# A change to a kernel

A Trainium2 kernel in Tile for eight cores. Each change is traced through the code before it is run; then its result is given, and at the end why.

## The inputs

From the reference program:

~~~python
kernel_name = 'mk_adj_preln_d1_adj_512_b7adfb'
_drawn_inputs = setup_float32
def setup_float32(seed: int = 0):
    np.random.seed(seed)
    _w = jnp.asarray
    def _rec_inputs():
        import jax
        import jax.numpy as jnp
        _gk = jax.random.key(0)
        x = -0.0002928 + 1 * jax.random.normal(jax.random.fold_in(_gk, 1), (2708, 512), jnp.float32)
        _a = jax.random.bernoulli(jax.random.fold_in(_gk, 2), 0.0118168, (2708, 2708))
        _a = jnp.logical_or(_a, jnp.swapaxes(_a, -1, -2))
        _a = jnp.logical_or(_a, jnp.eye(2708, dtype=bool))
        _af = _a.astype(jnp.float32)
        _af = _af * jax.random.uniform(jax.random.fold_in(_gk, 3), (2708, 2708), jnp.float32, 0.05, 1)
        adj = _af
        return x, adj
    x, adj = _rec_inputs()
    def _L0_gnn_setup():
        import jax, jax.numpy as jnp
        import numpy as np
        N, NFEAT, NHID = (8192, 512, 1024)
        def _gc(x, adj, W, b):
            return adj @ (x @ W) + b
        key = jax.random.key(0)
        ks = jax.random.split(key, 8)
        def glorot(k, shape):
            bound = 1.0 / np.sqrt(shape[0])
            return jax.random.uniform(k, shape, jnp.float32, -bound, bound)
        return {'x': jax.random.normal(ks[0], (N, NFEAT), jnp.float32), 'adj': jax.random.uniform(ks[1], (N, N), jnp.float32), 'W1': glorot(ks[2], (NFEAT, NHID)), 'b1': glorot(ks[3], (NHID,)), 'W2': glorot(ks[4], (NHID, NHID)), 'b2': glorot(ks[5], (NHID,)), 'W3': glorot(ks[6], (NHID, NFEAT)), 'b3': glorot(ks[7], (NFEAT,))}
    _L0_gnn_all = _L0_gnn_setup()
    _L0_gnn_in = {k: v for k, v in _L0_gnn_all.items() if k in ('W1', 'b1', 'W2', 'b2', 'W3', 'b3', )}
    del _L0_gnn_all
    return {
        "x": x,
        "adj": adj,
        "L0_gnn_W1": _L0_gnn_in["W1"],
        "L0_gnn_b1": _L0_gnn_in["b1"],
        "L0_gnn_W2": _L0_gnn_in["W2"],
        "L0_gnn_b2": _L0_gnn_in["b2"],
        "L0_gnn_W3": _L0_gnn_in["W3"],
        "L0_gnn_b3": _L0_gnn_in["b3"],
    }
def setup_float32(seed=0):
    import zlib
    import numpy as np
    out = dict(_drawn_inputs(seed))
    spreads = {}
    factors = {'L0_gnn_b1': 29.652, 'L0_gnn_b2': 200.0, 'L0_gnn_b3': 200.0}
    for name, (base, spread) in spreads.items():
        noise = np.random.default_rng([zlib.crc32(name.encode()), seed]).standard_normal(out[name].shape)
        drawn = base * np.exp(spread * noise) if base else spread * noise
        out[name] = jnp.asarray(drawn.astype(out[name].dtype))
    for name, factor in factors.items():
        out[name] = (out[name] * factor).astype(out[name].dtype)
    return out
def setup_inputs():
    return {k: jnp.asarray(v).astype(jnp.bfloat16) for k, v in setup_float32(0).items()}
~~~

## The kernel

This version passes the check below.

~~~python
from concourse import bass, mybir
from concourse.libnrt import PhysicalAddress
from concourse.masks import make_identity
from concourse.replica_groups import get_dma_mask_from_physical, logical_to_physical_core_id
F32 = mybir.dt.float32
BF = mybir.dt.bfloat16
ACT = mybir.ActivationFunctionType
ALU = mybir.AluOpType
ET = mybir.EngineType
N = 2708
D = 512
H = 1024
R = 8
S = 339
CW = 84
CLAST = N - CW
ROWS = 256 + CW
def input_shard_spec():
    return {}
def kernel(tc, ins, outs):
    nc = tc.nc
    x, adj = ins["x"], ins["adj"]
    W1, W2, W3 = ins["L0_gnn_W1"], ins["L0_gnn_W2"], ins["L0_gnn_W3"]
    b1, b2, b3 = ins["L0_gnn_b1"], ins["L0_gnn_b2"], ins["L0_gnn_b3"]
    out = outs[0]
    groups = [list(range(R))]
    from contextlib import ExitStack
    with ExitStack() as es:
        big = es.enter_context(tc.sbuf_pool(name="big", bufs=1))
        esA = es.enter_context(ExitStack())
        ps = es.enter_context(tc.psum_pool(name="ps", bufs=4))
        pst = es.enter_context(tc.psum_pool(name="pst", bufs=4))
        hbg = big.tile([128, R, D], BF, name="hbg")
        hcg = big.tile([112, 6, D], BF, name="hcg")
        y2g = [big.tile([128, R, 2, 256], BF, name=f"y2g{c}") for c in range(4)]
        y2gc = [big.tile([112, 6, 256], BF, name=f"y2gc{c}") for c in range(4)]
        y3g = big.tile([128, R, 2, D], BF, name="y3g")
        y3gc = big.tile([112, 6, D], BF, name="y3gc")
        og = [big.tile([128 if t < 2 else CW, R, D], BF, name=f"og{t}") for t in range(3)]
        ident = big.tile([128, 128], BF, name="ident")
        adjT = big.tile([128, 16, ROWS], BF, name="adjT")
        adjTc = big.tile([112, 6, ROWS], BF, name="adjTc")
        w1 = big.tile([128, 4, H], BF, name="w1")
        w2 = big.tile([128, 8, H], BF, name="w2")
        bb = big.tile([16, 128], BF, name="bb")
        bT = big.tile([128, 16], F32, name="bT")
        xo = big.tile([128, 3, D], BF, name="xo")
        z1T = big.tile([128, 4, ROWS], BF, name="z1T")
        h1T = big.tile([128, 8, ROWS], BF, name="h1T")
        h2T = big.tile([128, 8, ROWS], BF, name="h2T")
        pa = esA.enter_context(tc.sbuf_pool(name="pa", bufs=1))
        st = esA.enter_context(tc.sbuf_pool(name="st", bufs=6))
        spans = [(0, 1), (1, 2), (2, 4), (4, 6), (6, 8)]
        adjn = [pa.tile([128, 3, min(S * b + 1, N) - S * a], BF, name=f"adjn{a}") for a, b in spans]
        chunk_of = {r: (t, a) for t, (a, b) in zip(adjn, spans) for r in range(a, b)}
        adjc = pa.tile([128, 3, 6, 112], BF, name="adjc")
        eps = big.tile([128, 1], F32, name="eps")
        nc.vector.memset(eps[:], 1e-5)
        scr = big.tile([128, 1], F32, name="scr")
        make_identity(nc, ident[:])
        warm = big.tile([128, 512], BF, name="warm")
        nc.vector.memset(warm[:], 0.0)
        with tc.collective(replica_groups=groups, sems=16,
                           shared_outs=[t[:] for t in (hbg, hcg, *y2g, *y2gc, y3g, y3gc, *og)]) as cc:
            sems = iter(cc.sems)
            def gather(dst, src, pattern, **sizes):
                sem = next(sems)
                inc = cc.remote_dma_broadcast_einops(dst, src, remote_sem=sem, repeat=pattern, sizes=sizes or None)
                cc.wait_inc(sem, inc, acquire=[dst])
            xt = [pa.tile([128, 2, D], BF, name=f"xt{j}") for j in range(4)]
            def load_x(j):
                src = x[S * 2 * j:S * (2 * j + 2), :] if j < 3 else x[N - 2 * S:N, :]
                q = 0 if j < 3 else 8 * S - N
                nc.sync.dma_start(out=xt[j][:], in_=src.rearrange("(r q) f -> q r f", q=S)[q:q + 128])
            def load_adj(eng, rA, rC, j):
                a, b = spans[j]
                c0, c1 = S * a, min(S * b + 1, N)
                eng.dma_start(out=adjn[j][:, 0:2, :],
                              in_=adj[bass.ds(rA, 256), c0:c1].rearrange("(t p) f -> p t f", p=128))
                eng.dma_start(out=adjn[j][0:CW, 2, :], in_=adj[bass.ds(rC, CW), c0:c1])
            def row_regs(eng):
                pid = eng.partition_id()
                return pid == 0, eng.snap(pid * S), nc.s_assert_within(pid * S + 256 - ((pid + 1) // 8) * 5, 0, CLAST)
            load_x(0)
            load_x(1)
            own_root, rA, rC = row_regs(nc.scalar)
            nc.scalar.activation(scr[:], eps[:], ACT.Sqrt)
            load_adj(nc.scalar, rA, rC, 0)
            is_root, rowA, rowC = row_regs(nc.sync)
            load_adj(nc.sync, rowA, rowC, 1)
            nc.sync.dma_start(out=xo[:, 1, :], in_=x[bass.ds(rowA + 128, 128), :])
            nc.sync.dma_start(out=xo[0:CW, 2, :], in_=x[bass.ds(rowC, CW), :])
            load_x(2)
            load_adj(nc.sync, rowA, rowC, 2)
            load_x(3)
            load_adj(nc.sync, rowA, rowC, 3)
            load_adj(nc.sync, rowA, rowC, 4)
            nc.sync.dma_start(out=bb[0:8, :], in_=b1.rearrange("(m p) -> m p", p=128))
            nc.sync.dma_start(out=bb[8:16, :], in_=b2.rearrange("(m p) -> m p", p=128))
            def pack(r):
                c0 = S * r + 256 if r < 7 else CLAST
                ch, a = chunk_of[r]
                for ti in range(3):
                    n = 128 if ti < 2 else CW
                    nc.gpsimd.tensor_copy(adjc[0:n, ti, :, r * 14:(r + 1) * 14],
                                          ch[0:n, ti, c0 - S * a:c0 - S * a + CW].rearrange("i (p t) -> i t p", t=6))
            def pack_zeros():
                for ti in range(3):
                    n = 128 if ti < 2 else CW
                    nc.gpsimd.memset(adjc[0:n, ti, 5, 13:13 + 14 * 6 + 1:14], 0.0)
                    nc.gpsimd.memset(adjc[0:n, ti, 0:5, 98:99], 0.0)
            class Norm:
                def __init__(self, dst, src, p, n):
                    self.dst, self.src, self.p, self.n, self.raws = dst, src, p, n, {}
                    self.mv = st.tile([128, n, 2], F32, name=f"mv{n}")
                    self.rs = st.tile([128, n], F32, name=f"rs{n}")
                    self.nb = st.tile([128, n], F32, name=f"nb{n}")
                def raw(self, t):
                    p = self.p
                    self.raws[t] = st.tile([128, 6], F32, name="raw")
                    nc.vector.bn_stats(self.raws[t][0:p, :], self.src[0:p, t, :])
                def agg(self, t):
                    p = self.p
                    nc.vector.bn_aggr(self.mv[0:p, t, :], self.raws[t][0:p, :])
                def root(self):
                    p = self.p
                    nc.scalar.activation(self.rs[0:p, :], self.mv[0:p, :, 1], ACT.Sqrt, bias=eps[0:p, :])
                def recip(self):
                    p = self.p
                    nc.vector.reciprocal(self.rs[0:p, :], self.rs[0:p, :])
                def shift(self):
                    p = self.p
                    nc.vector.scalar_tensor_tensor(self.nb[0:p, :], self.mv[0:p, :, 0], -1.0, self.rs[0:p, :],
                                                   ALU.mult, ALU.mult)
                def apply(self, t):
                    p = self.p
                    nc.scalar.activation(self.dst[0:p, t, :], self.src[0:p, t, :], ACT.Relu,
                                         bias=self.nb[0:p, t:t + 1], scale=self.rs[0:p, t:t + 1])
            RT = ((0, 128), (128, 128), (256, CW))
            def evac(dst, src, on_act):
                if on_act:
                    nc.scalar.copy(dst, src)
                else:
                    nc.vector.tensor_copy(dst, src)
            def transposes_ab(r, on_act):
                ch, a = chunk_of[r]
                pt = pst.tile([128, 2, ROWS], BF, name="pt")
                for t in range(2):
                    c0 = S * (r - a) + 128 * t
                    for ti, (r0, n) in enumerate(RT):
                        nc.tensor.transpose(pt[:, t, r0:r0 + n], ch[0:n, ti, c0:c0 + 128], ident[0:n, 0:n])
                evac(adjT[:, 2 * r:2 * r + 2, :], pt[:], on_act)
            def transposes_c(k, on_act):
                pt = pst.tile([128, 2, ROWS], BF, name="pt")
                for t in range(2):
                    for ti, (r0, n) in enumerate(RT):
                        nc.tensor.transpose(pt[0:112, t, r0:r0 + n], adjc[0:n, ti, k + t, :], ident[0:n, 0:n])
                evac(adjTc[:, k:k + 2, :], pt[0:112, :, :], on_act)
            with tc.manual_schedule(engines={ET.PE, ET.DVE, ET.Activation, ET.Pool}):
                for i in range(9):
                    pw = pst.tile([128, 512], F32, name="pt")
                    nc.tensor.matmul(pw[:], warm[:, 0:128], warm[:], start=True, stop=True)
                acc = [ps.tile([128, ROWS], F32, name="acc") for m in range(4)]
                def s1(m, hb, p, at, first, last):
                    nc.tensor.matmul(acc[m][:], hb[0:p, m * 128:(m + 1) * 128], at, start=first, stop=last)
                h0 = [pa.tile([128, 2, D], BF, name=f"h0{j}") for j in range(4)]
                nm = [Norm(h0[j], xt[j], 128, 2) for j in range(4)]
                hol = pa.tile([128, 2, D], BF, name="hol")
                nb_ = Norm(hol[:, 0:1, :], xo[:, 1:2, :], 128, 1)
                nc_ = Norm(hol[:, 1:2, :], xo[:, 2:3, :], CW, 1)
                def s1a(r):
                    for m in range(4):
                        s1(m, h0[r // 2][:, r % 2, :], 128, adjT[:, 2 * r, :], r == 0, False)
                def keep_warm(n):
                    for i in range(n):
                        nc.tensor.matmul(acc[i % 4][:], warm[:, 0:128], warm[:, 0:ROWS], start=False, stop=False)
                D_, A_ = False, True
                def keep_warm(n):
                    for i in range(n):
                        nc.tensor.matmul(acc[i % 4][:], warm[:, 0:128], warm[:, 0:ROWS], start=False, stop=False)
                V_, A_ = False, True
                nm[0].raw(0)
                nm[0].raw(1)
                nm[0].agg(0)
                nm[0].agg(1)
                nm[0].root()
                nm[1].raw(0)
                nm[0].recip()
                nm[1].raw(1)
                nm[0].shift()
                nm[0].apply(0)
                transposes_ab(0, V_)
                transposes_ab(1, V_)
                pw = pst.tile([128, 512], F32, name="pt")
                for i in range(3):
                    nc.tensor.matmul(pw[:], warm[:, 0:128], warm[:], start=True, stop=True)
                s1a(0)
                nm[0].apply(1)
                nm[1].agg(0)
                nm[1].agg(1)
                nm[1].root()
                s1a(1)
                nb_.raw(0)
                nb_.agg(0)
                nb_.root()
                nm[1].recip()
                nm[1].shift()
                nm[1].apply(0)
                nm[2].raw(0)
                nb_.recip()
                nm[2].raw(1)
                nb_.shift()
                nm[2].agg(0)
                nm[2].agg(1)
                nm[1].apply(1)
                nm[2].root()
                nb_.apply(0)
                pack(0)
                pack(1)
                keep_warm(6)
                transposes_ab(2, V_)
                nm[2].recip()
                transposes_ab(3, V_)
                nm[2].shift()
                s1a(2)
                pack(2)
                gather(hbg[:], hol[:, 0, :], "R p f -> S p R f")
                nm[2].apply(0)
                nm[2].apply(1)
                nm[3].raw(0)
                nm[3].raw(1)
                nm[3].agg(0)
                nm[3].agg(1)
                nm[3].root()
                s1a(3)
                transposes_ab(4, V_)
                nm[3].recip()
                transposes_ab(5, V_)
                nm[3].shift()
                s1a(4)
                nm[3].apply(0)
                nm[3].apply(1)
                nc_.raw(0)
                nc_.agg(0)
                nc_.root()
                pack(3)
                transposes_ab(6, V_)
                nc_.recip()
                s1a(5)
                transposes_ab(7, V_)
                nc_.shift()
                nc_.apply(0)
                for r in range(4, 8):
                    pack(r)
                pack_zeros()
                gather(hcg[:], hol[0:CW, 1, :], "R (p t) f -> S (R p) t f", t=6)
                s1a(6)
                s1a(7)
                transposes_c(0, V_)
                transposes_c(2, A_)
                transposes_c(4, V_)
                nc.scalar.dma_start(out=w1[:], in_=W1.rearrange("(k p) n -> p k n", p=128))
                nc.scalar.dma_start(out=w2[:], in_=W2.rearrange("(k p) n -> p k n", p=128))
                for r in range(8):
                    for m in range(4):
                        s1(m, hbg[:, r, :], 128, adjT[:, 2 * r + 1, :], False, False)
                pb = pst.tile([128, 16], BF, name="pt")
                nc.tensor.transpose(pb[:], bb[:], ident[0:16, 0:16])
                nc.vector.tensor_copy(bT[:], pb[:])
                for m in range(4):
                    for t in range(6):
                        s1(m, hcg[:, t, :], 112, adjTc[:, t, :], False, t == 5)
                    if m % 2:
                        nc.scalar.copy(z1T[:, m, :], acc[m][:])
                    else:
                        nc.vector.tensor_copy(z1T[:, m, :], acc[m][:])
                def h1(m, ks, pm):
                    for k in ks:
                        nc.tensor.matmul(pm[:], w1[:, k, m * 128:(m + 1) * 128], z1T[:, k, :], start=k == 0, stop=k == 3)
                def h1_relu(m, pm):
                    if m % 2:
                        nc.vector.tensor_scalar(h1T[:, m, :], pm[:], bT[:, m:m + 1], 0.0, ALU.add, ALU.max)
                    else:
                        nc.scalar.activation(h1T[:, m, :], pm[:], ACT.Relu, bias=bT[:, m:m + 1])
                pms = [pst.tile([128, ROWS], F32, name="pt") for m in range(4)]
                for m in range(4):
                    h1(m, range(3), pms[m])
                for m in range(4):
                    h1(m, (3,), pms[m])
                    h1_relu(m, pms[m])
                for m in range(4, 8):
                    pm = ps.tile([128, ROWS], F32, name="acc")
                    h1(m, range(4), pm)
                    h1_relu(m, pm)
                esA.close()
                pb_ = es.enter_context(tc.sbuf_pool(name="pb", bufs=1, reuse_waits="tile"))
                w3 = pb_.tile([128, 8, D], BF, name="w3")
                b3b = pb_.tile([128, D], BF, name="b3b")
                xb = pb_.tile([128, 3, D], F32, name="xb")
                y2l = [pb_.tile([128, 3, 256], BF, name=f"y2l{c}") for c in range(4)]
                y3l = pb_.tile([128, 3, D], BF, name="y3l")
                yTp = es.enter_context(tc.sbuf_pool(name="yTp", bufs=2, reuse_waits="tile"))
                nc.scalar.dma_start(out=w3[:], in_=W3.rearrange("(k p) n -> p k n", p=128))
                nc.scalar.dma_start(out=b3b[:], in_=b3[:].unsqueeze(0).to_broadcast([128, D]))
                nc.scalar.dma_start(out=xo[:, 0, :], in_=x[bass.ds(rA, 128), :])
                def turn(dst, src, width):
                    pt = pst.tile([128, width], BF, name="pt")
                    for m in range(width // 128):
                        nc.tensor.transpose(pt[0:CW, m * 128:(m + 1) * 128], src[:, m, :], ident[:])
                    nc.vector.tensor_copy(dst, pt[0:CW, :])
                for c in range(4):
                    yT = yTp.tile([128, 2, CW], BF, name="yT")
                    pmA = pst.tile([128, 256], F32, name="pt")
                    pmB = pst.tile([128, 256], F32, name="pt")
                    pmC = pst.tile([128, 2, CW], F32, name="pt")
                    def y2_rows(pm, r0, ks):
                        for k in ks:
                            nc.tensor.matmul(pm[:], h1T[:, k, r0:r0 + 128], w2[:, k, c * 256:(c + 1) * 256],
                                             start=k == 0, stop=k == 7)
                    y2_rows(pmA, 0, range(7 if c == 0 else 0))
                    for m in range(2):
                        for k in range(8):
                            nc.tensor.matmul(pmC[:, m, :], w2[:, k, c * 256 + m * 128:c * 256 + (m + 1) * 128],
                                             h1T[:, k, 256:ROWS], start=k == 0, stop=k == 7)
                    nc.scalar.copy(yT[:], pmC[:])
                    y2_rows(pmA, 0, range(7 if c == 0 else 0, 8))
                    if c == 0:
                        y2_rows(pmB, 128, range(4))
                    nc.vector.tensor_copy(y2l[c][:, 0, :], pmA[:])
                    turn(y2l[c][0:CW, 2, :], yT, 256)
                    gather(y2gc[c][:], y2l[c][0:CW, 2, :], "R (p t) f -> S (R p) t f", t=6)
                    y2_rows(pmB, 128, range(4 if c == 0 else 0, 8))
                    nc.vector.tensor_copy(y2l[c][:, 1, :], pmB[:])
                    gather(y2g[c][:], y2l[c][:, 0:2, :], "R p t f -> S p R t f")
                def layer2(c0, c1):
                    for m in range(8):
                        c, f = m // 2, (m % 2) * 128
                        pm = ps.tile([128, c1 - c0], F32, name="acc")
                        for k in range(16):
                            nc.tensor.matmul(pm[:], y2g[c][:, k // 2, k % 2, f:f + 128], adjT[:, k, c0:c1],
                                             start=k == 0, stop=False)
                        for k in range(6):
                            nc.tensor.matmul(pm[:], y2gc[c][:, k, f:f + 128], adjTc[:, k, c0:c1],
                                             start=False, stop=k == 5)
                        nc.scalar.activation(h2T[:, m, c0:c1], pm[:], ACT.Relu, bias=bT[:, 8 + m:9 + m])
                def y3(ti):
                    r0, n = RT[ti]
                    pm = pst.tile([128, D], F32, name="pt")
                    for k in range(8):
                        nc.tensor.matmul(pm[0:n, :], h2T[:, k, r0:r0 + n], w3[:, k, :], start=k == 0, stop=k == 7)
                    nc.vector.tensor_copy(y3l[0:n, ti, :], pm[0:n, :])
                layer2(0, 256)
                y3(0)
                y3(1)
                gather(y3g[:], y3l[:, 0:2, :], "R p t f -> S p R t f")
                layer2(256, ROWS)
                pm = ps.tile([128, 4, CW], F32, name="acc")
                for m in range(4):
                    for k in range(8):
                        nc.tensor.matmul(pm[:, m, :], w3[:, k, m * 128:(m + 1) * 128], h2T[:, k, 256:ROWS],
                                         start=k == 0, stop=k == 7)
                y3T = pb_.tile([128, 4, CW], BF, name="y3T")
                nc.scalar.copy(y3T[:], pm[:])
                for ti, (r0, n) in enumerate(RT):
                    nc.gpsimd.tensor_tensor(xb[0:n, ti, :], xo[0:n, ti, :], b3b[0:n, :], ALU.add)
                po = [pst.tile([128, D], F32, name="pt") for _ in range(1)]
                def o_mm(pm, ti, ks, f0, f1):
                    r0, n = RT[ti]
                    for k in ks:
                        at, y = (adjT[:, k, r0:r0 + n], y3g[:, k // 2, k % 2, f0:f1]) if k < 16 else \
                            (adjTc[:, k - 16, r0:r0 + n], y3gc[:, k - 16, f0:f1])
                        nc.tensor.matmul(pm[0:n, 0:f1 - f0], at, y, start=k == 0, stop=k == 21)
                def o_add(pm, ti, f0, f1):
                    n = RT[ti][1]
                    nc.vector.tensor_tensor(og[ti][0:n, 0, f0:f1], pm[0:n, 0:f1 - f0], xb[0:n, ti, f0:f1], ALU.add)
                pcT = [ps.tile([128, CW], F32, name="acc") for _ in range(4)]
                def oT_mm(ks):
                    for k in ks:
                        for m in range(4):
                            at, y = (adjT[:, k, 256:ROWS], y3g[:, k // 2, k % 2, m * 128:(m + 1) * 128]) if k < 16 else \
                                (adjTc[:, k - 16, 256:ROWS], y3gc[:, k - 16, m * 128:(m + 1) * 128])
                            nc.tensor.matmul(pcT[m][:], y, at, start=k == 0, stop=k == 21)
                o_mm(po[0], 0, range(4), 0, D)
                turn(y3l[0:CW, 2, :], y3T, D)
                gather(y3gc[:], y3l[0:CW, 2, :], "R (p t) f -> S (R p) t f", t=6)
                o_mm(po[0], 0, range(4, 16), 0, D)
                oT_mm(range(8))
                o_mm(po[0], 0, range(16, 22), 0, D)
                o_add(po[0], 0, 0, D)
                oT_mm(range(8, 22))
                oT = pb_.tile([128, 4, CW], BF, name="oT")
                for m in range(4):
                    evac(oT[:, m, :], pcT[m][:], m % 2 == 1)
                pbh = pst.tile([128, 256], F32, name="pt")
                o_mm(pbh, 1, range(8), 0, 256)
                pt = pst.tile([128, D], BF, name="pt")
                for m in range(4):
                    nc.tensor.transpose(pt[0:CW, m * 128:(m + 1) * 128], oT[:, m, :], ident[:])
                o_add(pt, 2, 0, D)
                o_mm(pbh, 1, range(8, 22), 0, 256)
                o_add(pbh, 1, 0, 256)
                pbh = pst.tile([128, 256], F32, name="pt")
                o_mm(pbh, 1, range(22), 256, D)
                o_add(pbh, 1, 256, D)
                pieces = [(0, 0, D), (2, 0, D), (1, 0, 256), (1, 256, D)]
                osem = [next(sems) for _ in pieces]
                for arm in tc.SwitchCoreId([ET.Pool]):
                    rank = arm.logical % R
                    root = logical_to_physical_core_id(arm.logical - rank, arm.node_id_4)
                    pa_root = PhysicalAddress.from_phys(root, node_id=arm.node_id_4)
                    if rank == 0:
                        inc = sum(get_dma_mask_from_physical(
                            logical_to_physical_core_id(arm.logical + r, arm.node_id_4), root).bit_count()
                            for r in range(1, R))
                        for (ti, f0, f1), sem in zip(pieces, osem):
                            cc.wait_inc(sem, inc, acquire=[og[ti][:, 1:R, f0:f1]])
                    else:
                        for (ti, f0, f1), sem in zip(pieces, osem):
                            cc.remote_dma(og[ti][:, rank, f0:f1], og[ti][:, 0, f0:f1], remote_sem=sem,
                                          pid=pa_root.pnc, routing_id=pa_root.rid,
                                          dma_engine_mask=get_dma_mask_from_physical(arm.pa.phys, root))
                for ti, f0, f1 in pieces:
                    q = 128 * ti
                    n = 128 if ti < 2 else S - 256
                    nc.scalar.dma_start(out=out[q:q + n, f0:f1], in_=og[ti][0:n, 0, f0:f1], cond=own_root)
                    if ti < 2:
                        q0 = 8 * S - N
                        nc.sync.dma_start(out=out[S - q0:N, f0:f1].rearrange("(r q) f -> q r f", q=S)[q0 + q:q0 + q + n],
                                          in_=og[ti][:, 1:R, f0:f1], cond=is_root)
                    else:
                        nc.sync.dma_start(out=out[S:S * 7, f0:f1].rearrange("(r q) f -> q r f", q=S)[q:q + n],
                                          in_=og[ti][0:n, 1:7, f0:f1], cond=is_root)
                        nc.sync.dma_start(out=out[CLAST + 5:N, f0:f1], in_=og[ti][5:CW, 7, f0:f1], cond=is_root)
~~~

## The check

Each version is built for the chip and then run in the instruction-level simulator with its race detector on. The run must end, and the outputs must be finite and agree with the reference within bounds. A version can fail by a data race, a semaphore race, a deadlock, NaN or inf, wrong values, a read of memory that it has not written, or a refusal by the build. The simulator fills memory that was never written with NaN and refuses most reads of bytes that still belong to an earlier tile. Tile gives a tile its slot at its first write; tiles of one tag take their slots in the order in which the code first writes them, while other ready work may be reordered; a deadlock over slots is found when the kernel is built.

## Change 1, to the kernel above

~~~diff
--- before.py
+++ after.py
@@ -89,11 +89,11 @@
             is_root, rowA, rowC = row_regs(nc.sync)
             load_adj(nc.sync, rowA, rowC, 1)
             nc.sync.dma_start(out=xo[:, 1, :], in_=x[bass.ds(rowA + 128, 128), :])
-            nc.sync.dma_start(out=xo[0:CW, 2, :], in_=x[bass.ds(rowC, CW), :])
+            load_adj(nc.sync, rowA, rowC, 2)
             load_x(2)
-            load_adj(nc.sync, rowA, rowC, 2)
             load_x(3)
             load_adj(nc.sync, rowA, rowC, 3)
+            nc.sync.dma_start(out=xo[0:CW, 2, :], in_=x[bass.ds(rowC, CW), :])
             load_adj(nc.sync, rowA, rowC, 4)
             nc.sync.dma_start(out=bb[0:8, :], in_=b1.rearrange("(m p) -> m p", p=128))
             nc.sync.dma_start(out=bb[8:16, :], in_=b2.rearrange("(m p) -> m p", p=128))
@@ -171,13 +171,6 @@
                 def s1a(r):
                     for m in range(4):
                         s1(m, h0[r // 2][:, r % 2, :], 128, adjT[:, 2 * r, :], r == 0, False)
-                def keep_warm(n):
-                    for i in range(n):
-                        nc.tensor.matmul(acc[i % 4][:], warm[:, 0:128], warm[:, 0:ROWS], start=False, stop=False)
-                D_, A_ = False, True
-                def keep_warm(n):
-                    for i in range(n):
-                        nc.tensor.matmul(acc[i % 4][:], warm[:, 0:128], warm[:, 0:ROWS], start=False, stop=False)
                 V_, A_ = False, True
                 nm[0].raw(0)
                 nm[0].raw(1)
@@ -206,47 +199,46 @@
                 nm[1].recip()
                 nm[1].shift()
                 nm[1].apply(0)
+                nb_.recip()
+                transposes_ab(2, V_)
+                transposes_ab(3, V_)
+                nb_.shift()
+                s1a(2)
+                nm[1].apply(1)
+                s1a(3)
                 nm[2].raw(0)
-                nb_.recip()
                 nm[2].raw(1)
-                nb_.shift()
                 nm[2].agg(0)
                 nm[2].agg(1)
-                nm[1].apply(1)
+                nb_.apply(0)
                 nm[2].root()
-                nb_.apply(0)
                 pack(0)
                 pack(1)
-                keep_warm(6)
-                transposes_ab(2, V_)
-                nm[2].recip()
-                transposes_ab(3, V_)
-                nm[2].shift()
-                s1a(2)
                 pack(2)
                 gather(hbg[:], hol[:, 0, :], "R p f -> S p R f")
+                nm[3].raw(0)
+                nm[2].recip()
+                transposes_ab(4, V_)
+                nm[2].shift()
                 nm[2].apply(0)
-                nm[2].apply(1)
-                nm[3].raw(0)
                 nm[3].raw(1)
                 nm[3].agg(0)
                 nm[3].agg(1)
+                transposes_ab(5, V_)
+                s1a(4)
+                nm[2].apply(1)
                 nm[3].root()
-                s1a(3)
-                transposes_ab(4, V_)
                 nm[3].recip()
-                transposes_ab(5, V_)
+                transposes_ab(6, V_)
                 nm[3].shift()
-                s1a(4)
+                s1a(5)
                 nm[3].apply(0)
                 nm[3].apply(1)
                 nc_.raw(0)
                 nc_.agg(0)
                 nc_.root()
                 pack(3)
-                transposes_ab(6, V_)
                 nc_.recip()
-                s1a(5)
                 transposes_ab(7, V_)
                 nc_.shift()
                 nc_.apply(0)
~~~

### Trace

1. Hunks in order.
 - Sync loads: `load_adj(nc.sync, rowA, rowC, 2)` moves ahead of `load_x(2)`, and the `xo[0:CW, 2, :]` load moves behind `load_adj(..., 3)`. Buffers: adjn[2], xo, xt[2], xt[3].
 - Both `keep_warm` definitions and `D_` go. They touched the four acc banks and warm.
 - Layer 1 body: `keep_warm(6)` goes. Norm calls, `transposes_ab(2..6)` and `s1a(2..5)` are reordered. Touched: tags raw, mv, rs, nb and pt, the acc banks, adjT, h0, hol, and the hbg gather's surroundings.

2. Sync loads. Is any load lost or doubled? After the edit the queue holds adj 1, xo[1], adj 2, x 2, x 3, adj 3, xo[2], adj 4, bb. Each appears once. `rowC` comes from `row_regs(nc.sync)` above all of them. Destinations are separately named `pa` or `big` tiles with one first write each, so no load waits for a slot.

3. Removed names. Is `D_` or `keep_warm` still read? The remaining calls pass `V_` or `A_`, and `V_, A_ = False, True` stays. The only call was `keep_warm(6)`, and it is deleted, so no NameError follows.

4. Does the sum in acc depend on keep_warm? `nc.vector.memset(warm[:], 0.0)` makes its products zero and it used `start=False`, so it added zero. The opening of each bank is `s1(..., r == 0, False)` in `s1a(0)`, still the first write to acc[0..3]. By the Trainium skill's PSUM page, a first_mm clears the bits and overwrites, and later matmuls without it accumulate; the four acc tiles sit in separate banks (1360 bytes each, padded). Column coverage is the full 340 from `s1a(0)` on.

5. s1a operands, by hand.
 - `s1a(2)` reads h0[1][:,0] and adjT[:,4]: `nm[1].apply(0)` and `transposes_ab(2)` precede it.
 - `s1a(3)` reads h0[1][:,1] and adjT[:,6]: `nm[1].apply(1)` now stands just before, and `transposes_ab(3)` earlier.
 - `s1a(4)` reads h0[2][:,0] and adjT[:,8]: `nm[2].apply(0)` and `transposes_ab(4)` precede.
 - `s1a(5)` reads h0[2][:,1] and adjT[:,10]: `nm[2].apply(1)` and `transposes_ab(5)` precede.
 - `s1a(6)` and `s1a(7)` still follow `nm[3].apply(0)`, `nm[3].apply(1)`, `transposes_ab(6)` and `transposes_ab(7)`.
 Every writer is traced before its reader, so Tile records a true dependency for each.

6. Could a Norm step run on a stale statistic? The chain needed is raw, agg, root, recip, shift, apply.
 - nb_: root earlier, recip after `nm[1].apply(0)`, shift after `transposes_ab(3)`, apply before `nm[2].root()`.
 - nm[2]: raw 0, raw 1, agg 0, agg 1, root, recip, shift, apply 0, later apply 1.
 - nm[3]: raw 0, raw 1, aggs, root, recip, shift, applies.
 - nc_: same order as before.
 No `rs` is read between root and recip, and no `nb` before shift.

7. Slots of `raw`, six in `st`. First writes run nm0 (2), nm1 (2), nb_ (1), nm2 (2), nm3 (2), nc_ (1). The seventh, `nm[2].raw(1)`, reuses nm0's first, whose last reader `nm[0].agg(0)` is far earlier on DVE. The eighth and ninth reuse nm0's second and nm1's first, also aggregated; the tenth reuses nm1's second. The tags mv2, rs2 and nb2 have four tiles for six slots, and the n=1 tags have two.

8. Slots of `pt`, four banks. Transposes 2 to 7 still come in number order, each with its DVE `evac` traced immediately after. `transposes_ab(6)` needs the bank of an earlier tile whose evacuation or warm-up matmul lies behind it. In-order PE and DVE therefore wait only backwards. Before `transposes_ab(4)`, DVE runs `nm[3].raw(0)`, which needs xt[3]; that load waits on no compute. No cycle forms.

9. Gather and Pool. Is hol[:,0] filled before `gather(hbg[:], hol[:, 0, :], ...)`? `nb_.apply(0)` precedes it. Pool order stays pack 0, 1, 2, gather, pack 3, and the semaphores are still drawn in the same order, hbg first then hcg. `pack(2)` reads adjn[2], whose load only moved earlier. All cores share this order.

10. Bounds: `transposes_ab(3)` reads adjn[2] columns 339..594 of 679, unchanged.

11. Weighing: apart from the deleted `keep_warm(6)`, no operand, shape or tag count changes; only order does, and each moved reader keeps its writer ahead. The riskiest new access is `s1a(3)` on h0[1][:,1], closed by `nm[1].apply(1)` one line above. The forecast is a pass.

Verdict before the run: it passes the check (chance of passing: 96 in 100).

### Result

The version passed the check.

## Why change 1 passed

A near version read memory that it had not written, or went out of bounds:

~~~text
concourse.bass_interp.WorkerFailure: Worker process crashed during simulation: 1 (exit code 1), 2 (exit code 1), 3 (exit code 1), 4 (exit code 1), 5 (exit code 1), 6 (exit code 1), 7 (exit code 1), 8 (exit code 1)
Worker 1 raised RuntimeError: Attempt to read data for sbuf tensor h01_259 (id: 46) accessed memory that's uninitialized
(The other workers' errors are in this exception's `raised`, and on stderr.)
~~~

From that version to this one:

~~~diff
--- before.py
+++ after.py
@@ -205,6 +205,6 @@
                 nb_.shift()
                 s1a(2)
+                nm[1].apply(1)
                 s1a(3)
-                nm[1].apply(1)
                 nm[2].raw(0)
                 nm[2].raw(1)
~~~

The easiest place to break is the second half of `h0[1]`. `s1a(3)` multiplies `h0[r // 2][:, r % 2, :]`, which for r = 3 is `h0[1][:, 1, :]`, and the only writer of those bytes is `nm[1].apply(1)`.

The order of the calls in the code decides. The message and the diff show this rule at work: Tile ties a read to writes already traced, so a read traced before its only write has nothing to wait for. In this version `nm[1].apply(1)` stands directly before `s1a(3)`, so the matmuls wait for the ScalarE write.

The near version differs only in that pair, with `s1a(3)` first. Its message, "Attempt to read data for sbuf tensor h01_259 ... uninitialized", names `h0[1]` (tile name `h01`). The reading instruction is not named; it is likely the first matmul of `s1a(3)`, since `s1a(2)` reads half 0, which `nm[1].apply(0)` had written.

The other moved calls keep the same order: `nm[2].apply(0)` and `transposes_ab(4, V_)` precede `s1a(4)`, and `nm[2].apply(1)` and `transposes_ab(5, V_)` precede `s1a(5)`. Dropping `keep_warm(6)` removes only zero products, because `warm` is memset to 0.0.

On a chip. No chip run of this version is shown, and a pass in the simulator leaves that open.

The trace in hindsight. The forecast was right. Step 5 decided it, pairing `s1a(3)` with `nm[1].apply(1)` "just before"; step 11 named the same access as the riskiest, and the near version's message confirms that choice.

Recounted: 340 fp32 columns are 1360 bytes, within one 2 KiB bank; nine `raw` tiles come before nc_, which takes the tenth, on six slots, so the seventh is `nm[2].raw(1)`; adjn[2] has 679 columns and `transposes_ab(3)` reads 339 to 594. All agree with the code.

The pass settles for the simulator the slot doubts of steps 7 and 8 and the load order of step 2.

To carry over. When normalisation steps and the matmuls that use them are reordered in a traced Tile kernel, check for every half of each tile that its only writer is still called above the first reader.
